# A change to a kernel

A Trainium2 kernel in Tile for eight cores. Each change is traced through the code before it is run; then its result is given, and at the end why.

## The inputs

From the reference program:

~~~python
kernel_name = 'mk_cond_resid_d2_seqx_r4_6558fc'
~~~

The reference program's inputs, by name, type and shape, before any split over the cores:

~~~text
x: bfloat16 [2, 1024, 256]
cond_256: bfloat16 [2, 64]
L0_cond_q_right: bfloat16 [4, 64]
L0_cond_spectral_gate: bfloat16 [1, 1, 1, 64]
L1_cond_Wq: bfloat16 [256, 256]
L1_cond_Wk: bfloat16 [256, 256]
L1_cond_Wv: bfloat16 [256, 256]
L1_cond_Wo: bfloat16 [256, 256]
L1_cond_g1w: bfloat16 [256, 64]
L1_cond_g1b: bfloat16 [256]
L1_cond_b1w: bfloat16 [256, 64]
L1_cond_b1b: bfloat16 [256]
L1_cond_g2w: bfloat16 [256, 64]
L1_cond_g2b: bfloat16 [256]
L1_cond_b2w: bfloat16 [256, 64]
L1_cond_b2b: bfloat16 [256]
L1_cond_gate_w: bfloat16 [1024, 256]
L1_cond_hid_w: bfloat16 [1024, 256]
L1_cond_out_w: bfloat16 [256, 1024]
~~~

## The kernel

This version passes the check below. Lines that stand in the diff are not repeated here, as marked.

~~~python
import ml_dtypes
import numpy as np
from contextlib import ExitStack
import concourse.bass as bass
from concourse import mybir
from concourse.libnrt import PhysicalAddress
from concourse.replica_groups import get_dma_mask_from_physical, logical_to_physical_core_id
BF = mybir.dt.bfloat16
F32 = mybir.dt.float32
I32 = mybir.dt.int32
ACT = mybir.ActivationFunctionType
OP = mybir.AluOpType
AX = mybir.AxisListType
ET = mybir.EngineType
D_LO, D_HI = 1e-20, 1e30
def input_shard_spec():
    own = ("core_b", "hbm")
    return {
        "x": ("core_a", own, None),
        "L1_cond_gate_w": (own, None),
        "L1_cond_hid_w": (own, None),
        "L1_cond_out_w": (None, own),
    }
C_ID, C_DG, C_EYE, C_MSK, C_SEL = 0, 128, 192, 200, 208
N_SEL = 32
C_END = C_SEL + 2 * N_SEL
def _const_table():
    ls = np.array([[0, -1, -1, -1], [1, 0, -1, 1], [1, 1, 0, -1], [1, -1, 1, 0]], np.float32)
    rx = np.zeros((4, 4, 4), np.float32)
    rx[0] = np.eye(4)
    rx[1] = [[0, -1, 0, 0], [1, 0, 0, 0], [0, 0, 0, 1], [0, 0, -1, 0]]
    rx[2] = [[0, 0, -1, 0], [0, 0, 0, -1], [1, 0, 0, 0], [0, 1, 0, 0]]
    rx[3] = [[0, 0, 0, -1], [0, 0, 1, 0], [0, -1, 0, 0], [1, 0, 0, 0]]
    rx[1:] *= -1.0
    tab = np.zeros((128, C_END), np.float32)
    tab[:, C_ID:C_ID + 128] = np.eye(128)
    eye = np.eye(4)
    for p in range(128):
        jj = p // 64
        tab[p, C_DG + p % 64] = 1.0
        for i in range(4):
            for jt in range(2):
                tab[p, C_EYE + i * 2 + jt] = eye[i, 2 * jt + jj]
        tab[p, C_MSK + p // 16] = 0.25
    for jj in range(2):
        s = tab[:, C_SEL + jj * N_SEL:]
        s[0, 0:16] = eye.reshape(16)
        s[1, 0:16] = ls.reshape(16)
        for i in range(4):
            for jt in range(2):
                s[2 + i, 16 + jt * 4:20 + jt * 4] = rx[i].T[2 * jt + jj]
        s[0, 24] = s[1, 25] = 1.0
        for i in range(4):
            s[2 + i, 28 + i] = 1.0
    return tab
def kernel(tc, ins, outs):
    nc = tc.nc
    x = ins["x"].rearrange("b t d -> (b t) d")
    out = outs[0].rearrange("b t d -> (b t) d")
    W = lambda n: ins["L1_cond_" + n]
    table = nc.inline_tensor(_const_table().astype(ml_dtypes.bfloat16), name="const_table")
    pe, a, v, g, sp = nc.tensor, nc.scalar, nc.vector, nc.gpsimd, nc.sync
# ... lines 63 to 78 stand in the diff
        v.memset(landB[:, :, 256:257], 1.0)
        KR = ct([128, 3, 512], BF, "KR")
        VR = ct([128, 3, 544], BF, "VR")
        FR = ct([128, 3, 1536], BF, "FR")
        cc = es.enter_context(tc.collective(replica_groups=[list(range(8))],
                                            shared_outs=[landA[:], landB[:], landR[:], KR[:], VR[:], FR[:]], sems=5))
        kvsem, fsem, semA, semB, semR = cc.sems
        main = tc.manual_schedule(engines={ET.PE, ET.Activation, ET.DVE, ET.Pool, ET.SP})
        main.__enter__()
        qn = ct([6, 64], BF, "qn")
        gt = ct([1, 64], BF, "gt")
        tab = ct([128, C_END], BF, "tab")
        xs = ct([128, 2, 256], BF, "xs")
        gw = ct([128, 4, 2, 64], BF, "gw")
        gb = ct([128, 4, 2], BF, "gb")
        tb = ct([128, 64], BF, "tb")
        wn = {n: ct([128, 2, 256], BF, n) for n in ["Wq", "Wk", "Wv", "Wo", "gate_w", "hid_w", "out_w"]}
        qp = lambda n: W(n).rearrange("(q p) d -> p q d", p=128)
        qb = lambda n: W(n).rearrange("(q p) -> p q", p=128)
        sp.dma_start(out=tab[:], in_=table[:, :])
# ... lines 99 to 129 stand in the diff
        epsn = ct([128, 1], F32, "epsn")
# ... lines 131 to 155 stand in the diff
        q8 = qs[:, 24:32].rearrange("p (a b) -> p a b", a=2)
        v.tensor_mul(sq[:], q8, q8)
        nn = ct([128, 2], F32, "nn")
        lnn = ct([128, 2], F32, "lnn")
        lns = ct([128, 1], F32, "lns")
        rs = ct([128, 1], F32, "rs")
        prod = ct([128, 4, 2, 4], F32, "prod")
        Lb = qs[:, 0:16].rearrange("p (i o k) -> p i o k", i=4, o=1).broadcast_to([128, 4, 2, 4])
        Rb = qs[:, 16:24].rearrange("p (o j k) -> p o j k", o=1, j=2).broadcast_to([128, 4, 2, 4])
        M8 = ct([128, 8], F32, "M8")
        v.tensor_reduce(nn[:], sq[:], AX.X, OP.add)
        a.activation(lnn[:], nn[:], ACT.Ln, bias=epsq[:], accum_out=lns[:])
        a.activation(rs[:], lns[:], ACT.Exp, scale=-0.5)
        v.tensor_tensor(prod[:], Lb, Rb, OP.mult)
        v.tensor_reduce(M8[:].rearrange("p (i j) -> p i j", i=4), prod[:], AX.X, OP.add)
        v.tensor_scalar(M8[:], M8[:], tg[:, 0:1], None, OP.mult)
        M = ct([128, 4, 2], BF, "M")
        v.scalar_tensor_tensor(M[:].rearrange("p i j -> p (i j)"), M8[:], rs[:], tab[:, C_EYE:C_EYE + 8],
                               OP.mult, OP.add)
        A = ct([128, 2, 256], BF, "A")
        A2 = ct([128, 2, 256], BF, "A2")
        dg = tab[:, C_DG:C_DG + 64].rearrange("p (o c) -> p o c", o=1).broadcast_to([128, 4, 64])
# ... lines 178 to 184 stand in the diff
                            tb[:].rearrange("p (o d) -> p o d", o=1).broadcast_to([128, 4, 64]), OP.mult)
            gprods.append(gp)
        def gain_sums(s):
            gs = ct([128, 4], F32, f"gs{s}")
            v.tensor_reduce(gs[:], gprods[s][:], AX.X, OP.add)
            v.tensor_tensor(gs[:], gs[:], gb[:, 2 * s:2 * s + 2].rearrange("p a q -> p (a q)"), OP.add)
            gains.append(gs)
        gain_products(0)
        def transpose4(src, t16):
            for i in range(2):
                for q in range(2):
                    pe.transpose(t16[:, i * 256 + q * 128:i * 256 + q * 128 + 128],
                                 src[:, q, i * 128:(i + 1) * 128], ident)
        flat = lambda t: t.rearrange("p a b -> p (a b)")
# ... lines 199 to 267 stand in the diff
            if slot == 0:
                return KT[:, c, kt * 128:(kt + 1) * 128]
            return KR[:, slot - 1, c * 256 + kt * 128:c * 256 + kt * 128 + 128]
        def vals(slot, kt, h):
            if slot == 0:
                return VAv[:, kt, h, :]
            return VR[:, slot - 1, kt * 272 + h * 17:kt * 272 + h * 17 + 17]
# ... lines 275 to 316 stand in the diff
                yield arm, r, lambda d: logical_to_physical_core_id(
                    (arm.logical - r + d) % 128, arm.node_id_4, trn_type="TRN2")
        def send_to_batch(pairs, sem):
            for arm, r, phys in arms([ET.Pool]):
                for s in range(1, 4):
                    dst = phys(r // 4 * 4 + (r + s) % 4)
                    pa = PhysicalAddress.from_phys(dst, node_id=arm.node_id_4)
                    mask = get_dma_mask_from_physical(arm.pa.phys, dst)
                    for src, land_ in pairs:
                        cc.remote_dma(land_[:, 3 - s], src, remote_sem=sem, pid=pa.pnc, routing_id=pa.rid,
                                      dma_engine_mask=mask)
# ... lines 328 to 339 stand in the diff
                Ov = self.Ov = O[self.lt][:, 0:272].rearrange("p (h d) -> p h d", h=16)
                rec = wt_([128, 16, 1], F32, "rec")
                v.reciprocal(rec[:], Ov[:, :, 16:17])
                On = self.On = wt_([128, 256], BF, "On")
                v.tensor_tensor(On[:].rearrange("p (h d) -> p h d", h=16), Ov[:, :, 0:16],
                                rec[:].broadcast_to([128, 16, 16]), OP.mult)
            def check(self):
                ok = wt_([128, 16, 1], F32, "ok")
# ... lines 348 to 414 stand in the diff
            def y1(self, hf):
# ... lines 416 to 530 stand in the diff
            cc.remote_dma(land_[:, r], src, remote_sem=sem, pid=pa.pnc, routing_id=pa.rid,
                          dma_engine_mask=get_dma_mask_from_physical(arm.pa.phys, root))
        def root_wait(land_, sem, phys):
# ... lines 534 to 601 stand in the diff
        v.tensor_copy(alloki[:], allok[:])
        fine = nc.values_load(alloki[0:1, 0:1], engines=[ET.SP], min_val=0, max_val=1)
# ... lines 604 to 607 stand in the diff
~~~

## The check

Each version is built for the chip and then run in the instruction-level simulator with its race detector on. The run must end, and the outputs must be finite and agree with the reference within bounds. A version can fail by a data race, a semaphore race, a deadlock, NaN or inf, wrong values, a read of memory that it has not written, or a refusal by the build. The simulator fills memory that was never written with NaN and refuses most reads of bytes that still belong to an earlier tile. Tile gives a tile its slot at its first write; tiles of one tag take their slots in the order in which the code first writes them, while other ready work may be reordered; a deadlock over slots is found when the kernel is built. The race detector takes semaphore waits and drains, with what follows from them, as order. Queue order serves between TensorE's matmuls and transposes, except in the row-tile case below; on another engine it does not order a compute instruction's write after an earlier compute instruction's read, whatever the distance. It also counts as data races, when nothing orders them, two engines on one PSUM bank and 32-partition quadrant, reads included; two matmuls from different row tiles of one tiling mode into one bank and quadrant; and two Pool instructions in which different Q7 cores both read or both write the same 16 partitions, the cores being counted from each operand's start partition. A wait on an engine's compute instruction covers its earlier compute instructions. Most reads of SBUF or PSUM bytes last written under another tensor's name are refused, padding included.

## Change 1, to the kernel above

~~~diff
--- before.py
+++ after.py
@@ -63,16 +63,14 @@
     with ExitStack() as es:
         cp = es.enter_context(tc.tile_pool(name="cp", bufs=1))
         wk = es.enter_context(tc.tile_pool(name="wk", bufs=2))
-        pp = es.enter_context(tc.tile_pool(name="pp", bufs=4))
-        ps = es.enter_context(tc.tile_pool(name="ps", bufs=2, space=bass.MemoryType.PSUM))
-        po = es.enter_context(tc.tile_pool(name="po", bufs=1, space=bass.MemoryType.PSUM))
-        pm = es.enter_context(tc.tile_pool(name="pm", bufs=2, space=bass.MemoryType.PSUM))
+        pp = es.enter_context(tc.tile_pool(name="pp", bufs=7))
+        ps = es.enter_context(tc.tile_pool(name="ps", bufs=1, space=bass.MemoryType.PSUM))
         ct = lambda shape, dt, name: cp.tile(shape, dt, name=name)
         wt_ = lambda shape, dt, name: wk.tile(shape, dt, tag=name, name=name)
-        def pmt(name="pmt"):
-            return pm.tile([128, 512], F32, tag="m", name=name)
-        def pst(name="S"):
-            return ps.tile([128, 1024], F32, tag="S", name=name)
+        ntile = [0]
+        def bank(b, nb=1):
+            ntile[0] += 1
+            return ps.tile([128, 512 * nb], F32, name=f"ps{ntile[0]}", offset=b * 2048)
         landA = ct([128, 8, 256], BF, "landA")
         landB = ct([128, 8, 258], BF, "landB")
         landR = ct([128, 8, 256], BF, "landR")
@@ -99,31 +97,30 @@
         a.dma_start(out=qn[0:2], in_=ins["cond_256"][:, :])
         sp.dma_start(out=qn[2:6], in_=ins["L0_cond_q_right"][:, :])
         a.dma_start(out=gt[:], in_=ins["L0_cond_spectral_gate"].rearrange("a b c d -> (a b c) d"))
+        a.preload_act_table_set("natural_log_exp_and_others")
         sp.dma_start(out=xs[:], in_=x.rearrange("(q p) d -> p q d", p=128))
         for i, n in enumerate(["g1", "b1"]):
             g.dma_start(out=gw[:, i], in_=qp(n + "w"))
-        a.dma_start(out=wn["Wq"][:], in_=qp("Wq"))
-        a.dma_start(out=wn["Wk"][:], in_=qp("Wk"))
-        a.dma_start(out=wn["Wv"][:], in_=qp("Wv"))
+        sp.dma_start(out=wn["Wq"][:], in_=qp("Wq"))
+        sp.dma_start(out=wn["Wk"][:], in_=qp("Wk"))
         bat = sp.snap(sp.partition_id() // 4)
         sp.dma_start(out=tb[:], in_=ins["cond_256"][bass.ds(bat, 1), :].partition_broadcast(128))
         for i, n in enumerate(["g1", "b1"]):
             sp.dma_start(out=gb[:, i], in_=qb(n + "b"))
-        a.preload_act_table_set("natural_log_exp_and_others")
-        for n in ["gate_w", "hid_w", "out_w", "Wo"]:
+        for n in ["Wv", "gate_w", "hid_w", "out_w", "Wo"]:
             sp.dma_start(out=wn[n][:], in_=qp(n))
         for i, n in ((2, "g2"), (3, "b2")):
             sp.dma_start(out=gw[:, i], in_=qp(n + "w"))
             sp.dma_start(out=gb[:, i], in_=qb(n + "b"))
         ident = tab[:, C_ID:C_ID + 128]
         jk = ct([128, 512], BF, "jk")
-        ones = ct([128, 1], BF, "ones")
         VA = ct([128, 544], BF, "VA")
         VAv = VA[:].rearrange("p (k h d) -> p k h d", k=2, h=16)
         v.memset(jk[:], 0.0)
-        v.memset(ones[:], 1.0)
         jones = ct([128, 128], BF, "jones")
         v.memset(jones[:], 1.0)
+        mean = ct([128, 128], BF, "mean")
+        v.memset(mean[:], 1.0 / 256)
         mhalf = ct([128, 1], F32, "mhalf")
         v.memset(mhalf[:], -0.5)
         v.memset(VAv[:, :, :, 16:17], 1.0)
@@ -131,25 +128,22 @@
         epsq = ct([128, 1], F32, "epsq")
         v.memset(epsn[:], 1e-6)
         v.memset(epsq[:], 1e-8)
-        def rsqrt(dst, src, eps):
-            g.tensor_scalar(src, src, eps, None, OP.add)
-            g.tensor_tensor(dst, src, mhalf[:], OP.pow)
-        def warm(k, tile, n=256):
+        def warm(k, tile, n=512):
             for _ in range(k):
                 pe.matmul(tile[:, 0:n], jk[:, 0:128], jk[:, 0:n], start=True, stop=True)
-        oJ = po.tile([128, 512], F32, tag="O1", name="oJ")
-        warm(5, oJ, 512)
+        oJ = bank(7)
+        warm(4, oJ)
         mf = ct([128, 8], F32, "mf")
         g.tensor_copy(mf[:], tab[:, C_MSK:C_MSK + 8])
-        tq = pmt("tq")
+        tq = bank(0)
         for jj in range(2):
             r = slice(64 * jj, 64 * jj + 64)
             pe.matmul(tq[r, 0:N_SEL], qn[:], tab[0:6, C_SEL + jj * N_SEL:C_SEL + (jj + 1) * N_SEL],
                       start=True, stop=True)
-        tg = pmt("tg")
+        tg = bank(1)
         for jj in range(2):
             r = slice(64 * jj, 64 * jj + 64)
-            pe.matmul(tg[r, 0:1], gt[:], ones[0:1, :], start=True, stop=True)
+            pe.matmul(tg[r, 0:1], gt[:], jones[0:1, 0:1], start=True, stop=True)
         qs = ct([128, N_SEL], F32, "qs")
         v.tensor_copy(qs[:], tq[:, 0:N_SEL])
         sq = ct([128, 2, 4], F32, "sq")
@@ -178,7 +172,7 @@
         for jt in range(2):
             v.tensor_tensor(A[:, jt].rearrange("p (i c) -> p i c", i=4), dg,
                             M[:, :, jt:jt + 1].broadcast_to([128, 4, 64]), OP.mult)
-        gains, gprods = [], []
+        gains, gprods, bbs = [], [], []
         def gain_products(s):
             gp = ct([128, 4, 64], F32, f"gprod{s}")
             g.tensor_tensor(gp[:], gw[:, 2 * s:2 * s + 2].rearrange("p a q d -> p (a q) d"),
@@ -199,69 +193,86 @@
         xT = ct([128, 2, 256], BF, "xT")
         wt = {n: ct([128, 2, 256], BF, n + "T") for n in ["Wq", "Wk", "Wv", "Wo"]}
         FW = ct([128, 3, 512], BF, "FW")
-        t = po.tile([128, 512], F32, tag="O0", name="txT")[:].bitcast(BF)
+        t = bank(2)[:].bitcast(BF)
         transpose4(xs, t)
         a.copy(flat(xT[:]), t[:, 0:512])
-        tw = pst("tw")
-        tq16, tk16 = tw[:, 0:512].bitcast(BF), tw[:, 512:1024].bitcast(BF)
-        transpose4(wn["Wq"], tq16)
-        transpose4(wn["Wk"], tk16)
+        tqk = bank(3)[:].bitcast(BF)
+        transpose4(wn["Wq"], tqk)
+        transpose4(wn["Wk"], tqk[:, 512:1024])
         KT = ct([128, 2, 256], BF, "KT")
         Qs = ct([128, 2, 2, 128], BF, "Qs")
         QP = ct([128, 2, 2, 8, 128], BF, "QP")
         xn = ct([128, 2, 256], BF, "xn")
-        x1q = [pmt(f"x1{q}")[:, 0:256] for q in range(2)]
         tsl = [slice(q * 128, (q + 1) * 128) for q in range(2)]
-        warm(3, oJ)
+        x1T = [bank(4 + q)[:, 0:256] for q in range(2)]
+        tv16 = bank(6)[:].bitcast(BF)
+        def mean_square(dst, sqs):
+            for i in range(2):
+                pe.matmul(dst, mean[:], sqs[:, i * 128:(i + 1) * 128], start=i == 0, stop=i == 1)
+        def ln_exp(src, eps, name):
+            ln = wt_([128, 128], F32, "ln")
+            inv = wt_([128, 128], F32, name)
+            a.activation(ln[:], src, ACT.Ln, bias=eps)
+            a.activation(inv[:], ln[:], ACT.Exp, scale=-0.5)
+            return inv
         for q in range(2):
+            for c in range(2):
+                for i in range(2):
+                    pe.matmul(x1T[q][:, c * 128:(c + 1) * 128], A[:, i, c * 128:(c + 1) * 128], xT[:, i, tsl[q]],
+                              start=i == 0, stop=i == 1)
+        sqs = [wt_([128, 256], BF, "sqs") for q in range(2)]
+        for q in range(2):
+            a.activation(sqs[q][:], x1T[q], ACT.Square)
+        v.tensor_copy(flat(wt["Wq"][:]), tqk[:, 0:512])
+        v.tensor_copy(flat(wt["Wk"][:]), tqk[:, 512:1024])
+        gain_sums(0)
+        bb = ct([128, 2], BF, "bb")
+        v.tensor_copy(bb[:], gains[0][:, 2:4])
+        bbb = ct([128, 2, 128], BF, "bbb")
+        for i in range(2):
+            g.tensor_scalar(bbb[:, i], jones[:], gains[0][:, 2 + i:3 + i], None, OP.mult)
+        ms = [bank(0)[:, 0:128], bank(1)[:, 0:128]]
+        transpose4(wn["Wv"], tv16)
+        mean_square(ms[0], sqs[0])
+        mean_square(ms[1], sqs[1])
+        inv1 = [ln_exp(ms[q], epsn[:], "inv") for q in range(2)]
+        a.copy(flat(wt["Wv"][:]), tv16[:, 0:512])
+        tbias = bank(2)
+        bq = ct([128, 4], F32, "bq")
+        for j, (nm, c) in enumerate([("Wq", 0), ("Wk", 0), ("Wq", 1), ("Wk", 1)]):
             for i in range(2):
-                pe.matmul(x1q[q], xT[:, i, tsl[q]], A[:, i, :], start=i == 0, stop=i == 1)
-        tv = pst("tv")
-        tv16 = tv[:, 0:512].bitcast(BF)
-        transpose4(wn["Wv"], tv16)
-        warm(6, oJ)
-        ss1 = [wt_([128, 1], F32, "ss") for q in range(2)]
-        inv1 = [wt_([128, 1], F32, "inv") for q in range(2)]
-        for q in range(2):
-            junk = wt_([128, 256], BF, "junk")
-            ln = wt_([128, 1], F32, "ln")
-            a.activation(junk[:], x1q[q], ACT.Square, scale=1.0 / 16, accum_out=ss1[q][:])
-            a.activation(ln[:], ss1[q][:], ACT.Ln, bias=epsn[:])
-            a.activation(inv1[q][:], ln[:], ACT.Exp, scale=-0.5)
-        v.tensor_copy(flat(wt["Wq"][:]), tq16[:, 0:512])
-        v.tensor_copy(flat(wt["Wk"][:]), tk16[:, 0:512])
-        gain_sums(0)
-        z1 = []
-        def own_z(q):
-            z = wt_([128, 256], BF, "z")
-            v.tensor_scalar(z[:], x1q[q], inv1[q][:], None, OP.mult)
-            z1.append(z)
-        zt = {}
-        def own_zt(q, tiles):
+                pe.matmul(tbias[:, j:j + 1], wt[nm][:, i, c * 128:(c + 1) * 128], bb[:, i:i + 1],
+                          start=i == 0, stop=i == 1)
+        v.tensor_copy(bq[:], tbias[:, 0:4])
+        def own_xn(q):
             for i in range(2):
-                zt[q, i] = tiles[i]
-                pe.transpose(tiles[i], z1[q][:, i * 128:(i + 1) * 128], ident)
-        def own_xn(q, i, eng):
-            src, gi, bi = zt[q, i], gains[0][:, i:i + 1], gains[0][:, 2 + i:3 + i]
-            if eng is a:
-                a.activation(xn[:, i, tsl[q]], src, ACT.Identity, scale=gi, bias=bi)
-            else:
-                v.tensor_scalar(xn[:, i, tsl[q]], src, gi, bi, OP.mult, OP.add)
-        def own_proj(q, nm, c, dst):
+                v.scalar_tensor_tensor(xn[:, i, tsl[q]], x1T[q][:, i * 128:(i + 1) * 128], gains[0][:, i:i + 1],
+                                       inv1[q][:], OP.mult, OP.mult)
+        pr = {}
+        def own_proj(q, nm, c, t):
+            dst = pr[q, nm, c] = t
             for i in range(2):
                 pe.matmul(dst, wt[nm][:, i, c * 128:(c + 1) * 128], xn[:, i, tsl[q]], start=i == 0, stop=i == 1)
+        def own_proj_out(q, nm, c, eng):
+            dst = Qs[:, q, c] if nm == "Wq" else KT[:, c, tsl[q]]
+            j = 2 * c + (nm == "Wk")
+            if eng is a:
+                a.activation(dst, pr[q, nm, c], ACT.Identity, bias=bq[:, j:j + 1])
+            else:
+                v.tensor_scalar(dst, pr[q, nm, c], bq[:, j:j + 1], None, OP.add)
         def q_masks(lt, c, hs, eng):
             for h in hs:
-                m = tab[:, C_MSK + h:C_MSK + h + 1]
                 if eng is a:
                     a.activation(QP[:, lt, c, h], Qs[:, lt, c], ACT.Copy, scale=mf[:, h:h + 1])
                 else:
-                    eng.tensor_scalar(QP[:, lt, c, h], Qs[:, lt, c], m, None, OP.mult)
+                    eng.tensor_scalar(QP[:, lt, c, h], Qs[:, lt, c], tab[:, C_MSK + h:C_MSK + h + 1], None, OP.mult)
         vt = {}
-        def own_v(q):
-            t = vt[q] = pmt()
+        def own_v(q, t):
+            vt[q] = t
             for i in range(2):
-                pe.matmul(t[:, 0:256], xn[:, i, tsl[q]], wt["Wv"][:, i], start=i == 0, stop=i == 1)
+                pe.matmul(t[:, 0:256], bbb[:, i], wt["Wv"][:, i], start=i == 0, stop=False)
+            for i in range(2):
+                pe.matmul(t[:, 0:256], xn[:, i, tsl[q]], wt["Wv"][:, i], start=False, stop=i == 1)
         def own_v_out(q):
             v.tensor_copy(VAv[:, q, :, 0:16], vt[q][:, 0:256].rearrange("p (h d) -> p h d", h=16))
         def keys(slot, c, kt):
@@ -275,42 +286,48 @@
         def fw(n, s):
             j = ("gate_w", "hid_w", "out_w").index(n)
             return (FW[:, j] if s == 0 else FR[:, s - 1, j * 512:(j + 1) * 512]).rearrange("p (i m) -> p i m", i=2)
-        tiles = [(0, kt, lt, c) for lt in range(2) for kt in range(2) for c in range(2)]
-        tiles += [(s, kt, lt, c) for lt in range(2) for s in range(1, 4) for kt in range(2) for c in range(2)]
+        own = [[(0, kt, 0, 0, hf) for kt in range(2) for hf in range(2)] +
+               [(0, kt, 0, 1, hf) for hf in range(2) for kt in range(2)],
+               [(0, kt, 1, c, hf) for c in range(2) for kt in range(2) for hf in range(2)]]
+        rem = [[(s, kt, lt, c, hf) for s in range(1, 4) for kt in range(2) for c in range(2) for hf in range(2)]
+               for lt in range(2)]
+        EARLY = 6
+        units = own[0] + own[1][:EARLY] + rem[0] + own[1][EARLY:] + rem[1]
+        sizes = [1, 1, 2, 2, 2] + [3] * 18 + [2]
+        tiles, k = [], 0
+        for w in sizes:
+            tiles.append(units[k:k + w])
+            k += w
         n = len(tiles)
-        last = {lt: max(i for i, t in enumerate(tiles) if t[2] == lt) for lt in range(2)}
-        first = {lt: min(i for i, t in enumerate(tiles) if t[2] == lt) for lt in range(2)}
-        St, Pt, O = {}, {}, {}
-        def scores(i, hfs=(0, 1)):
-            s, kt, lt, c = tiles[i]
-            if i not in St:
-                St[i] = pst()
-            S = St[i]
-            for hf in hfs:
-                pe.matmul(S[:, hf * 512:(hf + 1) * 512], keys(s, c, kt),
+        St, Pt, O, ndone = {}, {}, {}, {0: 0, 1: 0}
+        tile_of = {u: (i, j) for i, us in enumerate(tiles) for j, u in enumerate(us)}
+        def scores(i):
+            S = St[i] = bank(3 * (i % 2), len(tiles[i]))
+            for j, (s, kt, lt, c, hf) in enumerate(tiles[i]):
+                pe.matmul(S[:, j * 512:(j + 1) * 512], keys(s, c, kt),
                           QP[:, lt, c, hf * 4:hf * 4 + 4].rearrange("p h l -> p (h l)"), start=True, stop=True)
         def probs(i):
-            P = Pt[i] = pp.tile([128, 1024], BF, tag="P", name="P")
-            S = St.pop(i)
-            for w in ((0, 512), (512, 1024)) if i == 0 else ((0, 1024),):
-                a.activation(P[:, w[0]:w[1]], S[:, w[0]:w[1]], ACT.Exp)
-        def weighted(i):
-            s, kt, lt, c = tiles[i]
-            P = Pt.pop(i)
-            if lt not in O:
-                O[lt] = po.tile([128, 512], F32, tag=f"O{lt}", name=f"O{lt}")
-            for hh in range(8):
-                h = c * 8 + hh
-                pe.matmul(O[lt][:, h * 17:(h + 1) * 17], P[:, hh * 128:(hh + 1) * 128], vals(s, kt, h),
-                          start=(i == first[lt] and hh == 0), stop=(i == last[lt] and hh == 7))
-        def ffn_weight(j, nm):
-            t16 = pmt()[:].bitcast(BF)
+            w = len(tiles[i]) * 512
+            P = Pt[i] = pp.tile([128, 1536], BF, tag="P", name="P")
+            a.activation(P[:, 0:w], St.pop(i)[:, 0:w], ACT.Exp)
+        def weighted(us):
+            for u in us:
+                s, kt, lt, c, hf = u
+                i, j = tile_of[u]
+                if lt not in O:
+                    O[lt] = bank(6 + lt)
+                for hh in range(4):
+                    h = c * 8 + hf * 4 + hh
+                    pe.matmul(O[lt][:, h * 17:(h + 1) * 17], Pt[i][:, j * 512 + hh * 128:j * 512 + hh * 128 + 128],
+                              vals(s, kt, h), start=ndone[lt] == 0, stop=ndone[lt] == 127)
+                    ndone[lt] += 1
+        twt = {}
+        def weight_tr(nm, t16):
+            twt[nm] = t16
             transpose4(wn[nm], t16)
-            v.tensor_copy(FW[:, j], t16[:, 0:512])
-        def wo_weight():
-            t16 = pmt()[:].bitcast(BF)
-            transpose4(wn["Wo"], t16)
-            v.tensor_copy(flat(wt["Wo"][:]), t16[:, 0:512])
+        def weight_out(nm):
+            dst = flat(wt["Wo"][:]) if nm == "Wo" else FW[:, ("gate_w", "hid_w", "out_w").index(nm)]
+            v.tensor_copy(dst, twt[nm][:, 0:512])
         def arms(engines):
             for arm in tc.SwitchCoreId(engines, n=512):
                 r = arm.logical % 8
@@ -328,12 +345,12 @@
         OT = ct([128, 2, 256], BF, "OT")
         xn2 = ct([128, 2, 256], BF, "xn2")
         act = ct([128, 8, 256], BF, "act")
-        resA = ct([128, 256], BF, "resA")
-        resB = ct([128, 258], BF, "resB")
+        resA, resB = landA[:, 0], landB[:, 0]
         okt = ct([128, 2, 16], BF, "okt")
+        k4 = lambda t: t.rearrange("p (k l) -> p k l", k=4)
         class Tail:
-            def __init__(self, lt, late):
-                self.lt, self.late = lt, late
+            def __init__(self, lt):
+                self.lt = lt
                 self.ls = slice(lt * 128, (lt + 1) * 128)
                 self.hv, self.e = {}, {}
             def norm(self):
@@ -348,67 +365,90 @@
                 v.tensor_scalar(ok[:], self.Ov[:, :, 16:17], D_LO, None, OP.is_ge)
                 v.scalar_tensor_tensor(okt[:, self.lt].rearrange("p (h o) -> p h o", o=1),
                                        self.Ov[:, :, 16:17], D_HI, ok[:], OP.is_le, OP.mult)
-            def tr(self):
-                self.trt = pst("tr") if self.late else pmt("tr")
-                t16 = self.trt[:, 0:512].bitcast(BF)
+            def tr(self, b):
+                t16 = bank(b)[:].bitcast(BF)
                 for i in range(2):
                     pe.transpose(t16[:, i * 128:(i + 1) * 128], self.On[:, i * 128:(i + 1) * 128], ident)
                 v.tensor_copy(OT[:, :, self.ls], t16[:, 0:256].rearrange("p (i l) -> p i l", i=2))
-            def h0(self):
-                self.h = po.tile([128, 512], F32, tag="O0", name="h") if self.late else pmt("h")
+            def h0(self, b):
+                self.h = bank(b)[:, 0:256]
+                for c in range(2):
+                    for i in range(2):
+                        pe.matmul(self.h[:, c * 128:(c + 1) * 128], A[:, i, c * 128:(c + 1) * 128],
+                                  xT[:, i, self.ls], start=c == 0 and i == 0, stop=False)
+            def h1(self):
+                for c in range(2):
+                    for i in range(2):
+                        pe.matmul(self.h[:, c * 128:(c + 1) * 128], wt["Wo"][:, i, c * 128:(c + 1) * 128],
+                                  OT[:, i, self.ls], start=False, stop=c == 1 and i == 1)
+            def square_act(self):
+                self.sq = wt_([128, 256], BF, "sqs")
+                a.activation(self.sq[:], self.h, ACT.Square)
+            def square_dve(self):
+                hs = wt_([128, 256], F32, "hs")
+                v.tensor_copy(hs[:], self.h)
+                self.h = hs[:]
+                self.sq = wt_([128, 256], BF, "sqs")
+                v.tensor_tensor(self.sq[:], hs[:], hs[:], OP.mult)
+            def rms_act(self, b):
+                t = bank(b)[:, 0:128]
+                mean_square(t, self.sq)
+                self.inv = ln_exp(t, epsn[:], "inv")[:]
+            def rms_pool(self, b):
+                t = bank(b)
                 for i in range(2):
-                    pe.matmul(self.h[:, 0:256], xT[:, i, self.ls], A[:, i], start=i == 0, stop=False)
-            def h1(self):
-                for i in range(2):
-                    pe.matmul(self.h[:, 0:256], OT[:, i, self.ls], wt["Wo"][:, i], start=False, stop=i == 1)
-            def rms(self):
-                junk = wt_([128, 256], BF, "junk")
-                self.ss = wt_([128, 1], F32, "ss")
-                self.inv = wt_([128, 1], F32, "inv")
-                self.hb = wt_([128, 256], BF, "hb")
-                if self.late:
-                    a.activation(junk[:], self.h[:, 0:256], ACT.Square, scale=1.0 / 16, accum_out=self.ss[:])
-                else:
-                    self.copy_h()
-                    v.scalar_tensor_tensor(junk[:], self.hb[:], 1.0 / 256, self.hb[:], OP.mult, OP.mult,
-                                           accum_out=self.ss[:])
-                rsqrt(self.inv[:], self.ss[:], 1e-6)
-            def copy_h(self):
-                v.tensor_copy(self.hb[:], self.h[:, 0:256])
-            def diag(self):
-                self.dg = wt_([128, 128], BF, "dgi")
-                v.tensor_scalar(self.dg[:], ident, self.inv[:], None, OP.mult)
+                    pe.matmul(t[:, 0:1], self.sq[:, i * 128:(i + 1) * 128], mean[:, 0:1], start=i == 0, stop=i == 1)
+                ss = wt_([128, 1], F32, "ss")
+                self.inv1 = wt_([128, 1], F32, "inv1")
+                v.tensor_scalar(ss[:], t[:, 0:1], 1e-6, None, OP.add)
+                g.tensor_tensor(self.inv1[:], ss[:], mhalf[:], OP.pow)
+            def spread(self, b):
+                dgi = wt_([128, 128], BF, "dgi")
+                v.tensor_scalar(dgi[:], ident, self.inv1[:], None, OP.mult)
+                self.inv = bank(b)[:, 0:128]
+                pe.matmul(self.inv, jones[:], dgi[:], start=True, stop=True)
             def xn(self):
                 for i in range(2):
-                    t = pmt("txn")
-                    pe.matmul(t[:, 0:128], self.hb[:, i * 128:(i + 1) * 128], self.dg[:], start=True, stop=True)
                     gi, bi = gains[1][:, i:i + 1], gains[1][:, 2 + i:3 + i]
-                    if self.late and i == 1:
-                        a.activation(xn2[:, i, self.ls], t[:, 0:128], ACT.Identity, scale=gi, bias=bi)
-                    else:
-                        v.tensor_scalar(xn2[:, i, self.ls], t[:, 0:128], gi, bi, OP.mult, OP.add)
-            def proj(self, nm, hf, pair):
-                if not pair:
-                    t = pmt()[:]
-                else:
-                    if nm == "gate_w":
-                        self.GH = pst("GH")
-                    t = self.GH[:, 0:512] if nm == "gate_w" else self.GH[:, 512:1024]
-                self.hv[nm, hf] = t
-                for k in range(4):
+                    u = wt_([128, 128], BF, f"u{i}")
+                    v.scalar_tensor_tensor(u[:], self.h[:, i * 128:(i + 1) * 128], gi, self.inv, OP.mult, OP.mult)
+                    v.tensor_scalar(xn2[:, i, self.ls], u[:], bi, None, OP.add)
+            def proj(self, nm, hf, b, ks=range(4)):
+                if 0 in ks:
+                    self.hv[nm, hf] = bank(b)
+                t = self.hv[nm, hf]
+                for k in ks:
                     w = fw(nm, hf * 2 + k // 2)
                     for i in range(2):
                         pe.matmul(t[:, k * 128:(k + 1) * 128], w[:, i, (k % 2) * 128:(k % 2) * 128 + 128],
                                   xn2[:, i, self.ls], start=i == 0, stop=i == 1)
-            def nonlin(self, hf):
-                e = self.e[hf] = wt_([128, 512], F32, "e")
-                a.activation(e[:], self.hv["gate_w", hf], ACT.Silu)
-            def gate(self, hf):
-                k4 = lambda t: t.rearrange("p (k l) -> p k l", k=4)
-                v.tensor_tensor(act[:, hf * 4:hf * 4 + 4, self.ls], k4(self.e[hf][:]), k4(self.hv["hid_w", hf]),
+            def gate_in(self, hf):
+                self.e[hf] = ct([128, 512], F32, f"e{hf}")
+                v.tensor_scalar(self.e[hf][:], self.hv["gate_w", hf][:], -80.0, None, OP.max)
+            def gate_exp(self, hf, part=0):
+                if part != 3:
+                    r = self.hv["r", hf] = ct([128, 512], F32, f"r{hf}")
+                    a.activation(r[:], self.e[hf][:], ACT.Exp, scale=-1.0)
+                    a.activation(r[:], r[:], ACT.Ln, bias=1.0)
+                if part != 2:
+                    r = self.hv["r", hf]
+                    a.activation(r[:], r[:], ACT.Exp, scale=-1.0)
+            def gate_hid(self, hf):
+                u = self.hv["u", hf] = ct([128, 512], F32, f"gh{hf}")
+                v.tensor_tensor(u[:], self.e[hf][:], self.hv["hid_w", hf][:], OP.mult)
+            def gate_out(self, hf):
+                v.tensor_tensor(act[:, hf * 4:hf * 4 + 4, self.ls], k4(self.hv["u", hf][:]), k4(self.hv["r", hf][:]),
                                 OP.mult)
-            def y0(self):
-                self.y = pmt("y") if self.late else po.tile([128, 512], F32, tag="O1", name="y")
+            def silu(self, hf):
+                self.e[hf] = wt_([128, 512], F32, "e")
+                a.activation(self.e[hf][:], self.hv["gate_w", hf][:], ACT.Silu)
+            def silu_out(self, hf, parts=1):
+                w = 4 // parts
+                for k in range(0, 4, w):
+                    v.tensor_tensor(act[:, hf * 4 + k:hf * 4 + k + w, self.ls], k4(self.e[hf][:])[:, k:k + w],
+                                    k4(self.hv["hid_w", hf][:])[:, k:k + w], OP.mult)
+            def y0(self, b):
+                self.y = bank(b)
                 for i in range(2):
                     pe.matmul(self.y[:, 0:256], xT[:, i, self.ls], A2[:, i], start=i == 0, stop=False)
                     pe.matmul(self.y[:, 0:256], OT[:, i, self.ls], wt["Wo"][:, i], start=False, stop=False)
@@ -416,115 +456,132 @@
                 for k in range(hf * 4, hf * 4 + 4):
                     pe.matmul(self.y[:, 0:256], act[:, k, self.ls], fw("out_w", k // 2)[:, k % 2],
                               start=False, stop=k == 7)
-            def out(self):
-                a.copy((resA[:], resB[:, 0:256])[self.lt], self.y[:, 0:256])
-        TA, TB = Tail(0, False), Tail(1, True)
+            def out(self, eng):
+                dst = (resA, resB[:, 0:256])[self.lt]
+                if eng is a:
+                    a.copy(dst, self.y[:, 0:256])
+                else:
+                    v.tensor_copy(dst, self.y[:, 0:256])
+        TA, TB = Tail(0), Tail(1)
         slots = {i: [] for i in range(n)}
         def at(i, *fs):
             slots[i] += fs
-        at(1, lambda: q_masks(1, 0, range(8), v))
-        at(2, lambda: q_masks(1, 1, range(8), v))
-        at(4, lambda: ffn_weight(0, "gate_w"))
-        at(5, lambda: ffn_weight(1, "hid_w"))
-        at(6, lambda: ffn_weight(2, "out_w"))
-        at(7, wo_weight, lambda: gain_sums(1))
-        b = last[0]
-        at(b, TA.norm)
-        at(b + 1, TA.tr, TA.check)
-        at(b + 2, TA.h0, TA.h1)
-        at(b + 3, TA.rms)
-        at(b + 6, TA.diag)
-        at(b + 7, TA.xn)
-        at(b + 9, lambda: TA.proj("gate_w", 0, False))
-        at(b + 10, lambda: TA.proj("hid_w", 0, False))
-        at(b + 11, TB.h0)
-        own_z(0)
-        otile = lambda j, nm: po.tile([128, 512], F32, tag=f"O{j}", name=nm)[:].bitcast(BF)[:, 0:128]
-        own_zt(0, [otile(0, "zt00"), otile(1, "zt01")])
-        own_xn(0, 0, v)
-        own_xn(0, 1, a)
-        q0, k0 = pst("q0"), pst("k0")
+        iA = max(tile_of[u][0] for u in rem[0])
+        late = own[1][:EARLY]
+        lag = {0: [], 1: tiles[0], 2: tiles[1] + tiles[2]}
+        def late_weights():
+            t = bank(7)[:].bitcast(BF)
+            twt["out_w"], twt["Wo"] = t[:, 0:512], t[:, 512:1024]
+        def part(nm, i):
+            for q in range(2):
+                pe.transpose(twt[nm][:, i * 256 + q * 128:i * 256 + q * 128 + 128],
+                             wn[nm][:, q, i * 128:(i + 1) * 128], ident)
+        at(5, lambda: weight_out("gate_w"), lambda: weight_out("hid_w"), late_weights, lambda: part("out_w", 0))
+        at(6, lambda: part("out_w", 1), lambda: part("Wo", 0))
+        at(7, lambda: part("Wo", 1), lambda: weight_out("out_w"), lambda: weight_out("Wo"), lambda: gain_sums(1))
+        at(9, lambda: weighted(late[:2]))
+        at(10, lambda: weighted(late[2:4]))
+        at(11, lambda: weighted(late[4:]))
+        at(iA, TA.norm, TA.check)
+        at(iA + 1, lambda: TA.tr(6))
+        at(iA + 2, lambda: TA.h0(6), TA.h1, TA.square_dve)
+        at(iA + 3, lambda: TA.rms_pool(6))
+        at(iA + 4, lambda: TA.spread(6), TA.xn)
+        at(iA + 5, lambda: TA.proj("gate_w", 0, 6, (0, 1)))
+        at(iA + 6, lambda: TA.proj("gate_w", 0, 6, (2, 3)), lambda: TA.gate_in(0))
+        at(iA + 7, lambda: TA.proj("hid_w", 0, 6), lambda: TA.gate_hid(0))
+        at(n - 2, lambda: TB.h0(0), lambda: TA.proj("gate_w", 1, 1), lambda: TA.gate_in(1))
+        t7 = bank(7)[:].bitcast(BF)
+        weight_tr("gate_w", t7[:, 0:512])
+        own_xn(0)
+        b0, b2, b6 = bank(0), bank(2), bank(6)
+        own_proj(0, "Wk", 0, b2[:, 0:128])
+        own_proj(0, "Wq", 0, b0[:, 0:128])
+        own_proj_out(0, "Wk", 0, a)
+        own_proj_out(0, "Wq", 0, v)
+        own_proj(0, "Wq", 1, b6[:, 0:128])
+        own_proj(0, "Wk", 1, b6[:, 128:256])
+        own_v(0, bank(1))
+        weight_tr("hid_w", t7[:, 512:1024])
+        q_masks(0, 0, range(3), v)
+        q_masks(0, 0, (3, 4), a)
+        scores(0)
+        q_masks(0, 0, (5, 6, 7), v)
+        scores(1)
+        own_xn(1)
+        b2 = bank(2)
         for c in range(2):
-            own_proj(0, "Wq", c, q0[:, c * 512:c * 512 + 128])
-            own_proj(0, "Wk", c, k0[:, c * 512:c * 512 + 128])
-        v.tensor_copy(flat(wt["Wv"][:]), tv16[:, 0:512])
-        own_z(1)
-        z16 = pmt("zt1")[:].bitcast(BF)
-        own_zt(1, [z16[:, 0:128], z16[:, 128:256]])
-        a.copy(Qs[:, 0], q0[:].rearrange("p (c l) -> p c l", c=2)[:, :, 0:128])
-        v.tensor_copy(KT[:, :, tsl[0]], k0[:].rearrange("p (c l) -> p c l", c=2)[:, :, 0:128])
-        q_masks(0, 0, range(5), v)
-        q_masks(0, 0, (5, 6, 7), a)
-        q_masks(0, 1, (5, 6, 7), g)
-        scores(0)
-        own_v(0)
-        q_masks(0, 1, range(5), v)
-        scores(1)
-        own_xn(1, 0, v)
-        own_xn(1, 1, v)
-        qk1 = pmt("qk1")
-        for c in range(2):
-            own_proj(1, "Wk", c, qk1[:, 256 + c * 128:256 + c * 128 + 128])
-        for c in range(2):
-            own_proj(1, "Wq", c, qk1[:, c * 128:c * 128 + 128])
+            own_proj(1, "Wk", c, b2[:, c * 128:(c + 1) * 128])
+        own_proj_out(0, "Wq", 1, v)
+        own_proj_out(1, "Wk", 0, v)
+        q_masks(0, 1, (6, 7), g)
         own_v_out(0)
-        v.tensor_copy(KT[:, :, tsl[1]], qk1[:, 256:512].rearrange("p (c l) -> p c l", c=2))
+        own_proj_out(0, "Wk", 1, v)
+        own_proj_out(1, "Wk", 1, v)
         for i in range(n):
             probs(i)
-            if i == 0:
-                own_v(1)
-                v.tensor_copy(Qs[:, 1], qk1[:, 0:256].rearrange("p (c l) -> p c l", c=2))
-                own_v_out(1)
             if i + 2 < n:
                 scores(i + 2)
-            weighted(i)
+            if i == 0:
+                b5 = bank(5)
+                own_v(1, b5[:, 256:512])
+                own_v_out(1)
+                q_masks(0, 1, range(6), v)
+                for c in range(2):
+                    own_proj(1, "Wq", c, b5[:, c * 128:(c + 1) * 128])
+                for c in range(2):
+                    own_proj_out(1, "Wq", c, v)
+                q_masks(1, 0, range(8), v)
+                q_masks(1, 1, range(8), v)
+            weighted(lag.get(i, tiles[i] if i not in (5, 6) else []))
             for f in slots[i]:
                 f()
-            if i == 0:
+            if i == 1:
                 send_to_batch(((KT[:].rearrange("p c m -> p (c m)"), KR), (VA[:], VR)), kvsem)
                 cc.wait_inc(kvsem, 6 * 16, acquire=[KR[:], VR[:]])
+                gain_products(1)
                 g.tensor_scalar(A2[:], A[:], 2.0, None, OP.mult)
-                gain_products(1)
             if i == 8:
                 send_to_batch(((FW[:].rearrange("p j m -> p (j m)"), FR),), fsem)
                 cc.wait_inc(fsem, 3 * 16, acquire=[FR[:]])
-        a.preload_act_table_set("silu_and_others")
+        TA.gate_exp(0)
+        TA.proj("hid_w", 1, 2)
         TB.norm()
-        TA.proj("gate_w", 1, True)
-        TA.proj("hid_w", 1, True)
-        TA.nonlin(0)
-        TB.tr()
+        TB.tr(3)
+        TA.gate_exp(1, 2)
         TB.h1()
         TB.check()
-        pe.matmul(TB.trt[:, 512:544], jones[:], okt[:].rearrange("p a h -> p (a h)"), start=True, stop=True)
-        TB.rms()
-        TA.nonlin(1)
-        TA.gate(0)
-        TB.copy_h()
-        TA.y0()
+        TB.square_act()
+        TA.gate_exp(1, 3)
+        TA.gate_hid(1)
+        TA.gate_out(0)
+        TB.rms_act(4)
+        a.preload_act_table_set("silu_and_others")
+        TA.y0(1)
         TA.y1(0)
-        TB.diag()
         TB.xn()
+        TB.proj("gate_w", 0, 5)
+        TB.silu(0)
+        TB.proj("hid_w", 0, 6)
+        TA.gate_out(1)
+        TB.proj("gate_w", 1, 3)
+        TB.silu(1)
+        TA.y1(1)
+        TB.proj("hid_w", 1, 4)
+        TB.silu_out(0)
+        TA.out(v)
+        TB.y0(7)
+        TB.y1(0)
+        TB.silu_out(1, 2)
+        TB.y1(1)
+        TB.out(a)
+        tcnt = bank(2)
+        pe.matmul(tcnt[:, 0:32], jones[:], okt[:].rearrange("p a h -> p (a h)"), start=True, stop=True)
         cnt = ct([128, 1], F32, "cnt")
         cnti = ct([1, 1], I32, "cnti")
-        v.tensor_reduce(cnt[:], TB.trt[:, 512:544], AX.X, OP.add)
+        v.tensor_reduce(cnt[:], tcnt[:, 0:32], AX.X, OP.add)
         v.tensor_copy(cnti[:], cnt[0:1])
         v.tensor_scalar(resB[:, 256:258], cnt[:].broadcast_to([128, 2]), 4095.5, None, OP.is_ge)
-        TA.gate(1)
-        TB.proj("gate_w", 0, True)
-        TB.proj("hid_w", 0, True)
-        TB.nonlin(0)
-        TA.y1(1)
-        TB.proj("gate_w", 1, True)
-        TB.proj("hid_w", 1, True)
-        TB.nonlin(1)
-        TA.out()
-        TB.gate(0)
-        TB.y0()
-        TB.y1(0)
-        TB.gate(1)
-        TB.y1(1)
-        TB.out()
         def send_to_root(land_, src, sem, arm, r, phys):
             root = phys(0)
             pa = PhysicalAddress.from_phys(root, node_id=arm.node_id_4)
@@ -534,68 +591,65 @@
             nrecv = sum(get_dma_mask_from_physical(phys(s), phys(0)).bit_count() for s in range(1, 8))
             cc.wait_inc(sem, nrecv, acquire=[land_[:, 1:8]])
         halves = out.rearrange("(r q p) d -> q p r d", p=128, q=2)
-        def store(q, own, land_):
-            sp.dma_start(out=halves[q][:, 0], in_=own[:, 0:256])
-            sp.dma_start(out=halves[q][:, 1:8], in_=land_[:, 1:8, 0:256])
+        def store(q, land_):
+            sp.dma_start(out=halves[q], in_=land_[:, :, 0:256])
         for arm, r, phys in arms([ET.Pool, ET.SP]):
             if r == 0:
                 cc.wait_entry_barrier(synchronizes=[landA[:]])
                 root_wait(landA, semA, phys)
-                store(0, resA, landA)
+                store(0, landA)
             else:
-                send_to_root(landA, resA[:], semA, arm, r, phys)
+                send_to_root(landA, resA, semA, arm, r, phys)
         main.__exit__(None, None, None)
         good = nc.values_load(cnti[0:1, 0:1], min_val=0, max_val=4096)
         with tc.If(good < 4096):
             for lt in range(2):
-                O[lt] = po.tile([128, 512], F32, tag=f"O{lt}", name=f"Of{lt}")
+                O[lt] = bank(6 + lt)
                 for h in range(16):
                     c, hh = h // 8, h % 8
-                    S = pst()
+                    S = bank(3 * (h % 2), 2)
                     for s in range(4):
                         mv = KT[:, c, :] if s == 0 else KR[:, s - 1, c * 256:c * 256 + 256]
                         pe.matmul(S[:, s * 256:(s + 1) * 256], QP[:, lt, c, hh], mv, start=True, stop=True)
                     mx = wt_([128, 1], F32, "mx")
                     v.tensor_reduce(mx[:], S[:], AX.X, OP.max)
                     v.tensor_scalar(mx[:], mx[:], -1.0, None, OP.mult)
-                    P = pp.tile([128, 1024], BF, tag="P", name="P")
-                    a.activation(P[:], S[:], ACT.Exp, bias=mx[:])
-                    t16 = pmt()[:].bitcast(BF)
+                    P = pp.tile([128, 1536], BF, tag="P", name="P")
+                    a.activation(P[:, 0:1024], S[:], ACT.Exp, bias=mx[:])
+                    t16 = bank(2 + 3 * (h % 2))[:].bitcast(BF)
                     for k in range(8):
                         pe.transpose(t16[:, k * 128:(k + 1) * 128], P[:, k * 128:(k + 1) * 128], ident)
-                    PT = pp.tile([128, 1024], BF, tag="P", name="PT")
-                    v.tensor_copy(PT[:], t16)
+                    PT = pp.tile([128, 1536], BF, tag="P", name="PT")
+                    v.tensor_copy(PT[:, 0:1024], t16)
                     for k in range(8):
                         pe.matmul(O[lt][:, h * 17:(h + 1) * 17], PT[:, k * 128:(k + 1) * 128], vals(k // 2, k % 2, h),
                                   start=(h == 0 and k == 0), stop=(h == 15 and k == 7))
-                T = Tail(lt, True)
+                T = Tail(lt)
                 T.norm()
-                T.tr()
-                T.h0()
+                T.tr(3)
+                T.h0(4)
                 T.h1()
-                T.rms()
-                T.copy_h()
-                T.diag()
+                T.square_act()
+                T.rms_act(5)
                 T.xn()
                 for hf in range(2):
-                    T.proj("gate_w", hf, True)
-                    T.proj("hid_w", hf, True)
-                    T.nonlin(hf)
-                    T.gate(hf)
-                T.y0()
+                    T.proj("gate_w", hf, 0)
+                    T.proj("hid_w", hf, 1)
+                    T.silu(hf)
+                    T.silu_out(hf)
+                T.y0(2)
                 T.y1(0)
                 T.y1(1)
-                T.out()
+                T.out(a)
         for arm, r, phys in arms([ET.Pool, ET.SP]):
             if r == 0:
                 cc.wait_entry_barrier(synchronizes=[landB[:]])
                 root_wait(landB, semB, phys)
-                store(1, resB, landB)
+                store(1, landB)
                 root_wait(landR, semR, phys)
             else:
-                send_to_root(landB, resB[:], semB, arm, r, phys)
-                send_to_root(landR, resA[:], semR, arm, r, phys)
-        v.tensor_copy(landB[0:1, 0:1, 256:257].rearrange("p r d -> p (r d)"), resB[0:1, 256:257])
+                send_to_root(landB, resB, semB, arm, r, phys)
+                send_to_root(landR, resA, semR, arm, r, phys)
         allok = ct([1, 1], F32, "allok")
         alloki = ct([1, 1], I32, "alloki")
         v.tensor_reduce(allok[:], landB[0:1, :, 256], AX.X, OP.min)
@@ -604,4 +658,5 @@
         with tc.If(fine < 1):
             for arm, r, phys in arms([ET.SP]):
                 if r == 0:
-                    store(0, resA, landR)
+                    sp.dma_start(out=halves[0][:, 0], in_=resA)
+                    sp.dma_start(out=halves[0][:, 1:8], in_=landR[:, 1:8])
~~~

### Trace

1. Hunks in order.
 - Pools: `ps`, `po` and `pm` become one PSUM pool with `bank(b, nb)` at `offset=b * 2048`; `pp` goes to 7 slots.
 - Loads: DMA queues move; `ones` goes, `mean` (1/256) comes; `warm`, `tq`, `tg` take banks 7, 0, 1.
 - Norm 1: transposed x1 in banks 4 and 5, means in 0 and 1, `tbias` in 2, `tv16` in 6, new `bb`, `bbb`, `bq`.
 - Attention: units of 512 columns, `scores` at bank 0 or 3, `weighted` lagged, `O` in banks 6 and 7.
 - Tail: new rms paths, gate by Exp/Ln or Silu, explicit banks.
 - Results: `resA, resB = landA[:, 0], landB[:, 0]`; `store` now reads all eight slots of its landing tile; the fallback uses new banks.

2. Setup banks. Could a second tile on a bank be written while the first still has a later reader in the code? Bank 0: `tq` is read by `v.tensor_copy(qs[:], ...)`, then `ms[0]` is read by `ln_exp`, then `b0`. Bank 1: `tg` is read by the `M8` multiply, then `ms[1]`, then `own_v(0, bank(1))`. Bank 2: `t` is copied to `xT`, `tbias` to `bq`, then `b2`. Banks 4 and 5: `x1T`, last read by `own_xn(0)` and `own_xn(1)`. Each reader stands before the next tile's first write, so no slot cycle here.

3. Accumulation bits. `tbias` runs four two-matmul groups one after another; each start clears bits of the bank but not data, as the Trainium skill's PSUM page says, and each group is closed before the next start. In `h0`, `start=c == 0 and i == 0` clears once; the c=1 columns then overwrite and i=1 adds. `h1` adds with no start, and no other matmul enters that tile between. `O` starts at `ndone[lt] == 0`; 32 units times 4 heads is 128, matching `stop=ndone[lt] == 127`. Sound.

4. Norm arithmetic. `mean` transposed times the squares gives the mean square of each token on all 128 partitions, so `inv1[q]` broadcasts along features; `own_xn` takes x1T from PSUM and `inv1` from SBUF, one PSUM tensor. Beta moves into `bq` (Wq, Wk) and into `bbb` for V. Column j is 2c plus (nm is Wk); the list `("Wq", 0), ("Wk", 0), ("Wq", 1), ("Wk", 1)` gives the same order. The masks scale after the bias. Values agree.

5. Tiles by hand. `own[0]` has 8 units: sizes 1, 1, 2, 2, 2 are tiles 0 to 4. The six early lt=1 units are tiles 5 and 6. `rem[0]`, 24 units, is tiles 7 to 14, so iA=14. Two plus 24 units fill tiles 15 to 22 by threes and tile 23 by two. 8+54+2=64, n=24.

6. First trips. `scores(0)` needs `QP` heads 0 to 3 and `KT[:, 0, 0:128]`: masks `range(3)` and `(3, 4)` precede it, and the Wk copy on `a` too. `scores(1)` needs heads 4 to 7, done. At i=0, `scores(2)` writes banks 0 and 1 after `probs(0)` and `own_v_out(0)`, and reads kt=1 keys already copied. Then `b5 = bank(5)` follows `own_xn(1)`. `scores(3)` at i=1 needs c=1 masks, `range(6)` at i=0 plus 6, 7 on Pool. `scores(5)` at i=3 takes banks 3 to 5, after `b5`'s readers. All written first.

7. Does `P` run out of 7 slots? Tiles 5 and 6 are consumed at slots 9 to 11 by `late[:2]`, `late[2:4]`, `late[4:]`. `P` 5 is last read at slot 10 and `P` 6 at slot 11, which leaves five slots for the other tiles until then. Each other tile is read in its own trip or the next, so five suffice and there is no deadlock.

8. Bank 7: `t7` is read by two `weight_out` calls at slot 5 before `late_weights` takes the bank; that tile is read at slot 7; `O[1]` begins at slot 9. `FW` is complete before the send at i=8. Bank 6: `b6` is read before the loop, `O[0]` from i=1 to slot 14, then `tr`, `h0`, `rms_pool`, `spread`, gate and hid at slots 15 to 21, each read by `v` before the next. `square_dve` moves h to SBUF, leaving `self.inv` as the only PSUM input of `xn`.

9. End. At slot 22 `TB.h0(0)` and gate bank 1 follow `probs(22)`; tile 23 uses 3 and 4. `TB.tr(3)` and `TB.rms_act(4)` follow `probs(23)`. `TA.y0(1)` follows `gate_in(1)`; hid in bank 2 is read by `gate_hid(1)` before `tcnt`; `TB.y0(7)` follows `norm` and `check`. TB's gate and hid tiles take 5, 6, 3, 4, each free by then. The fallback uses 6/7, 0-1, 3-4, 2, 5, then 3, 4, 5, 0, 1, 2, with no tile outlived.

10. Do two engines collide on a bank? `x1T` is read by `a` (Square) and then `v`, joined by `inv1`. `b5` sees PE writes after `v` reads inside one tile, where Tile orders same-bank pairs of different engines. The Trainium skill makes reads against reads an error too, but here the data chain orders them.

11. Gate numbers: e is clamped at -80, so Exp(-e) is at most about 5.5e34: finite. `gate_exp(1, 2)` then `(1, 3)` complete r1 before `gate_out(1)`. Ln and Exp both precede the `silu_and_others` preload.

12. Landing tiles. The root's own slot 0 is written by `v`/`a`; remote cores write slots 1 to 7 (`land_[:, r]`), and `acquire=[land_[:, 1:8]]` covers those. The store reads slot 0 under the landing tile's own name. `resB[:, 256:258]` is written before it is sent, and the minimum reads column 256. A later `landA[:, 0]` write in the fallback follows the earlier store and sends by Tile's tracking. How `wait_entry_barrier` treats a local write made before it is not printed; the bytes are disjoint.

13. Space: `pp` grows from 8192 to 21504 bytes and six F32 [128, 512] tiles add 12288. The landing and received tiles come to about 28 KB, the rest is small: far from the limit.

14. Weighing: no fault is found. The riskiest new access is the local write of `landA[:, 0]` beside remote arrivals; `land_[:, r]` with r from 1 to 7 keeps them apart. The bank reuse closes at each last reader. A pass is expected.

Verdict before the run: it passes the check (chance of passing: 83 in 100).

### Result

The version passed the check.

## Why change 1 passed

A near version deadlocked:

~~~text
concourse.bass_interp.DeadlockException: Deadlock detected!
Tile ps40_5274 (needed by I-5275, InstMatmult from kernel.py::371) is waiting for a slot of tag 'offset=12288 bytes=2048 bufs=1 align_bytes=32' of pool 'ps' (bufs=1); all of that tag's slots are held by ps23_390.
If the tiles on a line above must be live at the same time, raise bufs= for their tag or give some of them another tag.
If tiles on the same bytes must be live at the same time, give one of them other bytes, for example with offset= or a larger ring window.
Core 0, ins I-5276, InstMatmult from kernel.py::371 deadlocked waiting for instruction I-5275, InstMatmult from kernel.py::371 to start in instruction I-5276
[cut]
~~~

From that version to this one:

~~~diff
--- before.py
+++ after.py
@@ -435,7 +435,8 @@
                     a.activation(r[:], r[:], ACT.Exp, scale=-1.0)
             def gate_hid(self, hf):
-                v.tensor_tensor(self.e[hf][:], self.e[hf][:], self.hv["hid_w", hf][:], OP.mult)
+                u = self.hv["u", hf] = ct([128, 512], F32, f"gh{hf}")
+                v.tensor_tensor(u[:], self.e[hf][:], self.hv["hid_w", hf][:], OP.mult)
             def gate_out(self, hf):
-                v.tensor_tensor(act[:, hf * 4:hf * 4 + 4, self.ls], k4(self.e[hf][:]), k4(self.hv["r", hf][:]),
+                v.tensor_tensor(act[:, hf * 4:hf * 4 + 4, self.ls], k4(self.hv["u", hf][:]), k4(self.hv["r", hf][:]),
                                 OP.mult)
             def silu(self, hf):
@@ -482,6 +483,6 @@
         at(10, lambda: weighted(late[2:4]))
         at(11, lambda: weighted(late[4:]))
-        at(iA, TA.norm)
-        at(iA + 1, lambda: TA.tr(6), TA.check)
+        at(iA, TA.norm, TA.check)
+        at(iA + 1, lambda: TA.tr(6))
         at(iA + 2, lambda: TA.h0(6), TA.h1, TA.square_dve)
         at(iA + 3, lambda: TA.rms_pool(6))
~~~

The easiest place to break is bank 6 at the end of the first half. `O[0] = bank(6 + lt)` lives there, and `TA.tr(6)` opens a new tile on the same bytes. Both `norm` and `check` read `O[0]` through `self.Ov`.

This version runs `at(iA, TA.norm, TA.check)` at slot 14 and `at(iA + 1, lambda: TA.tr(6))` at slot 15. The last reader of `O[0]` therefore stands before the first write of the new tile.

The near version had `at(iA + 1, lambda: TA.tr(6), TA.check)`. Its message names `offset=12288`, which is 6 × 2048, so bank 6. ps40_5274, whose first write is a matmul, waits for a slot held by ps23_390. `bank` numbers its tiles in call order: the 23rd call is `O[0] = bank(6 + lt)` at i=1, and the 40th is the one in `TA.tr(6)` at slot 15. Line 371 of the message is the `pe.transpose` in `tr`, so the holder is `O[0]` and the blocked matmul is a transpose of `tr`. `check` stood behind the `v.tensor_copy` of `tr` on `v`, whose order `tc.manual_schedule` fixes, and still had to read the held tile, so it was never released.

The deciding rule comes from the checker text and the message: a tile takes its slot at its first write, in code order, and the slot must have been released, which cannot happen while a reader of the old tile is held behind that write, as `tc.manual_schedule` holds `check` behind `tr` here. The build stopped, so the near version was never run. The diff's other hunk plays no part in the deadlock: it mends a separate fault, in which `gate_hid(0)` overwrote `e[0]` at slot 21 before `TA.gate_exp(0)` read it after the loop.

The second half escapes otherwise: `TB.check` follows `TB.tr(3)`, but `O[1]` is in bank 7, first reused by `TB.y0(7)` after the check.

On a chip. No chip run of this version is shown, and a pass in the simulator leaves that open.

The trace in hindsight. The forecast was right. Step 6 asks more of `scores(3)` than it needs: tile 3 holds only `hf=0` units, so c=1 masks 0 to 3 suffice, and masks 4 to 7 are first read by tile 4. Step 8 decided it: it put `O[0]` in bank 6 up to slot 14 with `tr` at 15, but never named `check` as a second reader of `O[0]`, the very read that the near version moved too late. Step 9 named that read only for the second half, before `TB.y0(7)`.

Recounted: 24 tiles, iA=14, 128 head matmuls per half, 21504 and 12288 bytes all hold.

Step 12 rested on an unprinted `wait_entry_barrier` detail. The pass settles in the simulator the doubt over a local write of `landA[:, 0]`, which step 14 ranked riskiest.

To carry over. When a change pins PSUM tiles to fixed offsets, list every reader of the old tile, side checks included, and confirm that each stands in the code before the first write of the next tile on that bank.
